# A change to a kernel

A Trainium2 kernel in raw Bass. Each change is traced through the code before it is run; then its result is given, and at the end why.

## The inputs

From the reference program:

~~~python
kernel_name = 'mk_flamingo_gated_d1_seqx_r4_3d3011'
~~~

The reference program's inputs, by name, type and shape:

~~~text
x: float32 [4, 512, 512]
ctx_1024: float32 [4, 512, 256]
g_xattn: float32 [1]
g_ffn: float32 [1]
L0_xattn_in_proj_w: float32 [512, 256]
L0_xattn_conv_w: float32 [512, 4]
L0_xattn_conv_b: float32 [512]
L0_xattn_x_proj_w: float32 [48, 512]
L0_xattn_dt_proj_w: float32 [512, 16]
L0_xattn_dt_proj_b: float32 [512]
L0_xattn_A_log: float32 [512, 16]
L0_xattn_D: float32 [512]
L0_ffn_Wr: float32 [32, 512]
L0_ffn_U: float32 [32, 512, 16]
L0_ffn_V: float32 [32, 16, 512]
L0_ffn_attr: float32 [32, 32]
L0_ffn_Wa: float32 [1, 32]
~~~

## The kernel

This version passes the check below. Parts that the changes do not touch are left out, as marked.

~~~python
from contextlib import ExitStack
import concourse.bass as bass
from concourse import mybir
ALU = mybir.AluOpType
ACT = mybir.ActivationFunctionType
F32 = mybir.dt.float32
I32 = mybir.dt.int32
U32 = mybir.dt.uint32
P = 128
Q = 4
EPS = 1e-5
GATE_EPS = 1e-8
RING = 12
DECAYS = 3
BANKS = 3
U_RING = 6
POOL_SETS = [[2, 5], [2, 4, 6], [2, 4, 6], [1, 3, 5, 7]]
def flamingo(nc, x, ctx_t, g_xattn, g_ffn, in_w_t, conv_w, conv_b, x_w_t, dt_w_t, dt_b, a_log, d_skip,
             router_t, u_w, v_w, attr_t, attr_w, out):
    B, L, E = x.shape
    DM = ctx_t.shape[1]
    KD = DM // P
    DR = dt_w_t.shape[0]
    NS = a_log.shape[1]
    S = router_t.shape[1]
    R = u_w.shape[1] // S
    AD = attr_t.shape[0]
    TAPS = conv_w.shape[1]
    BROW = 32
    PAIRS = NS // 2
    TILES = B * Q
    BLOCKS = B * Q
    H = L // 2
    PHASE = [(b, k, 0, L) for b in range(B - 1) for k in range(Q)]
    PHASE += [(B - 1, k, c0, H) for c0 in (0, H) for k in range(Q)]
    F = len(PHASE)
    LAST = F - 1
    SPLIT = Q * (B - 1)
    EARLY = TILES - 2
    assert L == E == Q * P and S * R == Q * P and TAPS == 4 and NS == 16
    def rows_ready(T):
        return Q * (T // Q + 1) if T < EARLY else F
    def pool_pairs(b):
        return POOL_SETS[b]
    def pe_pairs(b):
        return [p for p in range(PAIRS) if p not in POOL_SETS[b]]
    def by_act(b, p):
        return b > 0 and p == pe_pairs(b)[-1]
    def on_pool(f, n):
        return n // 2 in POOL_SETS[PHASE[f][0]]
    def on_dve(f, n):
        return f == 0 and n < 2
    PE_TILES = [(f, n) for f in range(F) for n in range(NS) if not on_pool(f, n) and not on_dve(f, n)]
    POOL_TILES = [(f, p) for f in range(F) for p in pool_pairs(PHASE[f][0])]
    DIAGONALS = [(0, p) for p in pe_pairs(0)[1:] + [0]]
    DIAGONALS += [(b, p) for b in range(1, B) for p in pe_pairs(b) if not by_act(b, p)]
    by_pe = {tile: i for i, tile in enumerate(PE_TILES)}
    by_pool = {tile: i for i, tile in enumerate(POOL_TILES)}
    PE_LAST = dict(PE_TILES)
    def position(tile):
        return NS * tile[0] + tile[1]
    def first_phase(b):
        return PHASE.index((b, 0, 0, L if b + 1 < B else H))
    STATS = {}
    for T in range(EARLY):
        STATS.setdefault(rows_ready(T) + (0, 0, 1, 2)[T % Q] if rows_ready(T) < F else rows_ready(T), []).append(T)
    TURN = {}
    def pass_through(kind, i):
        TURN[kind, i] = len(TURN)
    pass_through("b", 0)
# ... lines 71 to 84 left out
    HELD = {11: [0, 1], 12: [2, 3], 13: [4, 5], 14: [6], 15: [7]}
    with ExitStack() as ctx:
        def sb(name, shape, dt=F32):
            return ctx.enter_context(nc.sbuf_tensor(name, shape, dt))
        def psum(name, shape):
            return ctx.enter_context(nc.psum_tensor(name, shape, F32))
        def sem(name):
            return ctx.enter_context(nc.semaphore(name))
# ... lines 93 to 108 left out
        v_sb = sb("v_sb", [P, Q, E])
# ... lines 110 to 123 left out
        c_bc = sb("c_bc", [P, NS, L])
# ... lines 125 to 128 left out
        state = sb("state", [P, RING, L])
# ... lines 130 to 151 left out
        hug = sb("hug", [P, S * R])
        hug_t = sb("hug_t", [P, Q, P])
        ot = sb("ot", [P, E])
        out_rows = out.rearrange("b l e -> (b l) e")
        at_sb = hug[0:AD, 0:S]
        wa_wide = hug[0:AD, P:2 * P]
        bc_rows = nc.dram_tensor("bc_rows", [B * 2 * NS, L], F32).ap()
        p_s = [psum(f"p_s{i}", [P, L]) for i in range(BANKS)]
        p_y = psum("p_y", [P, Q, P])
        p_v = psum("p_v", [P, E])
        p_f = psum("p_f", [P, E])
        p_pr = psum("p_pr", [P, L])
# ... lines 164 to 174 left out
        s_cbc = [sem(f"c_broadcast{i}") for i in range(PAIRS)]
        s_out = sem("out_stored")
# ... lines 177 to 189 left out
        pe_v = sem("pe_v")
# ... lines 191 to 194 left out
        ac_turn = sem("act_turn_copied")
# ... lines 196 to 199 left out
        ac_pre = sem("act_residual_placed")
        ac_h = sem("act_h")
        ac_e = sem("act_exp_scores")
        ac_out = sem("act_out")
        ve_tap = sem("dve_taps")
        ve_u = sem("dve_u")
        ve_dl = sem("dve_delta")
        ve_zs = sem("dve_z_statistics")
        ve_du = sem("dve_du")
        ve_dbu = sem("dve_dbu")
        ve_scan = sem("dve_scanned")
        ve_sz = sem("dve_silu_z")
        ve_x2 = sem("dve_gated_y_and_residual")
        ve_fs = sem("dve_residual_statistics")
        ve_top = sem("dve_top")
        ve_g = sem("dve_gates")
        ve_hug = sem("dve_gated_hu")
        po_diag = sem("pool_diagonals")
# ... lines 218 to 220 left out
        po_cs = sem("pool_c_times_state")
# ... lines 222 to 224 left out
        def conv_bank(q):
            return bank_open[q] if q < 5 else p_pr
        def conv_v(q):
            return x2[:, q // Q, q % Q, :] if q < 5 else vsp[:, :]
        def close_place(T, which):
            return c_bc[:, Q * which + T % Q, :]
        def h_of(T):
            return h[:, :] if T < EARLY else close_place(T, 0)
        def ht_of(T):
            return h_t[:, :, :] if T < EARLY else close_place(T, 1).rearrange("p (k m) -> p k m", m=P)
        def hug_of(T):
            return hug[:, :] if T < EARLY else close_place(T, 2)
        def hugt_of(T):
            return hug_t[:, :, :] if T < EARLY else close_place(T, 3).rearrange("p (k m) -> p k m", m=P)
        def ot_of(T):
            return ot[:, :] if T < EARLY else state[:, T % Q, :]
        p_y_rows = p_y[:, :, :].rearrange("p t m -> p (t m)")
        v_close = {14: p_v, 15: p_f}
        hu_close = {14: p_pr, 15: p_s[0]}
        sc_close = {14: p_s[1], 15: p_y_rows}
        turn_close = {15: p_s[2]}
        def v_bank(T):
            return v_close.get(T, p_v)
        def hu_bank(T):
            return hu_close.get(T, p_f)
        def sc_bank(T):
            return sc_close.get(T, p_f)
        def turn_bank(kind, i):
            if kind in ("h", "hug") and i in turn_close:
                return turn_close[i][:, :].rearrange("p (t m) -> p t m", m=P)
            return p_tr
        def x2_of(T):
            return x2[:, T // Q % 2, T % Q, :]
        def slot(g):
            return state[:, g % RING, :]
        def diagonals_of(p):
            return pair_b[:, p, :].rearrange("p (n t m) -> p n t m", n=2, m=P)
        def rows_of_b(p):
            return pair_b[:, p, :].rearrange("p (n l) -> p n l", n=2)
        def broadcasts_of_b(b, p):
            return sum(p in pool_pairs(a) for a in range(b + 1)) + (p == 0)
        ZOPS = 6
        FOPS = 3
        GOPS = 9
        def wait_for_du(eng, f):
            if f:
                eng.wait_ge(po_du, f)
            else:
                eng.wait_ge(ve_du, 1)
        block = ctx.enter_context(nc.Block())
        @block.sync
        def _(eng):
            def load_ctx(b):
                eng.dma_start(cx[:, :, :], ctx_t[b].rearrange("(k p) l -> p k l", p=P)).then_inc(s_cx, 16)
            def load_x(b, k):
                eng.dma_start(xs[:, b % 2, k, :], x[b, k * P:(k + 1) * P, :]).then_inc(s_x[b % 2][k], 16)
            def store_bc(b):
                eng.wait_ge(ac_xd, b + 1)
                eng.dma_start(bc_rows[b * 2 * NS:(b + 1) * 2 * NS, :], xd[BROW:BROW + 2 * NS, :]).then_inc(s_cst, 16)
                eng.wait_ge(s_cst, 16 * (b + 1))
            def broadcast(b, row, dest):
                rows = bc_rows[b * 2 * NS + row:b * 2 * NS + row + 2, :].rearrange("a l -> (a l)")
                return eng.dma_start(dest.rearrange("p a l -> p (a l)"), rows.partition_broadcast(P))
            def broadcast_b(b, p):
                if b:
                    before = first_phase(b) - 1
                    if p in pool_pairs(b - 1):
                        eng.wait_ge(po_dbu, by_pool[before, p] + 1)
                    else:
                        eng.wait_ge(pe_dbu, by_pe[before, 2 * p + 1] + 1)
                broadcast(b, 2 * p, rows_of_b(p)).then_inc(s_bbc[p], 16)
            def broadcast_c(b, p):
                if b:
                    eng.wait_ge(po_cs, PAIRS * (Q * b - 1) + p + 1)
                broadcast(b, NS + 2 * p, c_bc[:, 2 * p:2 * p + 2, :]).then_inc(s_cbc[p], 16)
            def store_out(T):
                eng.wait_ge(ac_out, T + 1)
                eng.dma_start(out_rows[T * P:(T + 1) * P, :], ot_of(T)).then_inc(s_out, 16)
            by_rows = in_w_t.rearrange("(k p) e -> p k e", p=P)
            eng.dma_start(w_in[:, :, 0:P], by_rows[:, :, 0:P]).then_inc(s_first, 16)
            load_ctx(0)
            eng.dma_start(w_in[:, :, P:], by_rows[:, :, P:]).then_inc(s_rest, 16)
            eng.dma_start(cw[:, :, :], conv_w.rearrange("(c p) k -> p c k", p=P)).then_inc(s_conv, 16)
            with nc.allow_non_contiguous_dma(reason="one number for each channel"):
# ... lines 309 to 361 left out
                        load_x(b + 1, j)
                if turning:
                    for p in range(4, PAIRS):
                        broadcast_c(b + 1, p)
            for T in range(EARLY, TILES):
                store_out(T)
            eng.wait_ge(s_out, 16 * TILES)
        @block.gpsimd
        def _(eng):
            eng.memset(w_small[:, :, DR:BROW], 0.0).then_inc(po_k, 1)
            eng.memset(ident[:, :], 0.0).then_inc(po_k, 1)
            eng.memset(one_row[:, :], 0.0).then_inc(po_k, 1)
            eng.memset(eps_c[:, :], EPS).then_inc(po_k, 1)
# ... lines 375 to 382 left out
            def diagonals(b, i):
# ... lines 384 to 388 left out
                if i == 0 or b == 0:
                    eng.wait_ge(ac_turn, TURN["b", b] + 1)
                if b:
                    before = first_phase(b) - 1
# ... lines 393 to 401 left out
            def times_u(f):
                b, k, c0, w = PHASE[f]
                eng.wait_ge(ve_dl, f + 1)
                eng.wait_ge(pe_turn, TURN["du", f - 1] + 1)
                eng.wait_ge(po_dbu, by_pool[f, pool_pairs(b)[0]])
                if f == 1:
                    eng.wait_ge(ve_dbu, 2)
                eng.tensor_tensor(du[:, 0:w], delta[:, f % 2, 0:w], u[:, (Q * b + k) % U_RING, c0:c0 + w],
                                  ALU.mult).then_inc(po_du, 1)
            def times_b(f, p):
                b, k, c0, w = PHASE[f]
# ... lines 413 to 415 left out
                if i >= 2:
                    before, q = POOL_TILES[i - 2]
                    eng.wait_ge(ve_scan, NS * before + 2 * q + 2)
                elif i == 1:
                    eng.wait_ge(ve_scan, 2)
                if p == pool_pairs(b)[0]:
                    wait_for_du(eng, f)
                eng.tensor_tensor(dbu[:, i % 2, :, 0:w], du[:, 0:w].unsqueeze(1).to_broadcast([P, 2, w]),
                                  rows_of_b(p)[:, :, c0:c0 + w], ALU.mult).then_inc(po_dbu, 1)
            def times_c(f, p):
                b, k, c0, w = PHASE[f]
                g = NS * f + 2 * p
                eng.wait_ge(ve_scan, g + 2)
                if k == 0:
                    eng.wait_ge(s_cbc[p], 16 * (b + 1))
                pair = state[:, g % RING:g % RING + 2, 0:w]
                if c0 + w < L:
                    eng.tensor_copy(carry[:, k, 2 * p:2 * p + 2], pair[:, :, w - 1]).then_inc(po_carry, 1)
                    eng.wait_ge(po_carry, PAIRS * (f - SPLIT) + p + 1)
                eng.tensor_tensor(pair, pair, c_bc[:, 2 * p:2 * p + 2, c0:c0 + w], ALU.mult).then_inc(po_cs, 1)
            def scale_of_z(b):
                eng.wait_ge(ve_zs, 2 * Q * (b + 1))
# ... lines 438 to 442 left out
                eng.wait_ge(po_zs, ZOPS * b + 2)
                eng.tensor_tensor(zr[:, b % 2, 0, :], zv[:, 1, :], half[:, :], ALU.mult).then_inc(po_zs, 1)
                eng.tensor_tensor(zv[:, 0, :], zv[:, 1, :], minus_half[:, :], ALU.mult).then_inc(po_zs, 1)
                eng.wait_ge(po_zs, ZOPS * b + 4)
                eng.tensor_tensor(zr[:, b % 2, 1, :], zmv[:, :, 0], zv[:, 0, :], ALU.mult).then_inc(po_zs, 1)
                eng.wait_ge(po_zs, ZOPS * b + 5)
                eng.wait_ge(ac_k, 2)
                eng.tensor_scalar(zr[:, b % 2, 2:4, :], zr[:, b % 2, 0:2, :], gx[:, :], None, ALU.mult).then_inc(po_zs, 1)
            def scale_of_f(T):
                i = T % Q
                eng.wait_ge(ve_fs, FOPS * T + 3)
                if T >= Q:
                    eng.wait_ge(ac_h, T - Q + 1)
                eng.tensor_tensor(fr[:, i, 0:1], fmv[:, i, 1:2], minus_half[:, 0:1], ALU.pow).then_inc(po_fs, 1)
                eng.wait_ge(po_fs, 2 * T + 1)
                eng.tensor_scalar(fr[:, i, 1:2], fmv[:, i, 0:1], fr[:, i, 0:1], -1.0, ALU.mult, ALU.mult).then_inc(po_fs, 1)
# ... lines 459 to 520 left out
        def _(eng):
            def in_projection(q):
                b, e = q // Q, q % Q
                eng.wait_ge(s_cx, 16 * (b + 1))
                if q == 1:
                    eng.wait_ge(s_rest, 16)
                if q >= 5:
                    eng.wait_ge(ve_dl, q - 3)
                for k in range(KD):
                    mm = eng.matmul(conv_bank(q)[:, :], w_in[:, k, e * P:(e + 1) * P], cx[:, k, :],
                                    start=(k == 0), stop=(k == KD - 1))
                mm.then_inc(pe_in, 1)
            def small_projection(b, blocks):
                for k in blocks:
                    eng.wait_ge(ve_u, Q * b + Q if b else k + 1)
                    mm = eng.matmul(p_pr[0:BROW + 2 * NS, :], w_small[:, k, :], u[:, (Q * b + k) % U_RING, :],
                                    start=(k == 0), stop=(k == Q - 1))
                if Q - 1 in blocks:
                    mm.then_inc(pe_xd, 1)
            def dt_projection(f):
                b, e, c0, w = PHASE[f]
                eng.wait_ge(ac_xd, b + 1)
                if f:
                    eng.wait_ge(ve_dl, f)
                if f > 1:
                    eng.wait_ge(ve_u, min(f + Q, BLOCKS))
                eng.matmul(p_pr[:, 0:w], w_dt[:, e * P:(e + 1) * P], xd[0:DR + 1, c0:c0 + w],
                           start=True, stop=True).then_inc(pe_dt, 1)
            def bank_free(kind, i):
                if kind in ("h", "hug") and i in turn_close:
                    if kind == "hug":
                        eng.wait_ge(ac_turn, TURN["h", i] + 1)
                    else:
                        eng.wait_ge(ve_scan, NS * F)
                elif kind == "hug" and i == EARLY:
                    eng.wait_ge(ac_turn, TURN["h", i] + 1)
                elif TURN[kind, i]:
                    eng.wait_ge(ac_turn, TURN[kind, i])
            def turn_b(b):
                eng.wait_ge(ac_xd, b + 1)
                bank_free("b", b)
                for t in range(Q):
                    mm = eng.transpose(p_tr[:, t, 0:NS], xd[BROW:BROW + NS, t * P:(t + 1) * P],
                                       ident[BROW:BROW + NS, BROW:BROW + NS])
                mm.then_inc(pe_turn, 1)
            def turn(kind, i, source, blocks=Q):
                bank_free(kind, i)
                for k in range(blocks):
                    mm = eng.transpose(turn_bank(kind, i)[:, k, :], source[:, k * P:(k + 1) * P], ident[:, :])
                mm.then_inc(pe_turn, 1)
            def turn_du(f):
                wait_for_du(eng, f)
                turn("du", f, du[:, :], PHASE[f][3] // P)
            def turn_sz(f):
                eng.wait_ge(ve_sz, f + 1)
                turn("sz", f, zh[:, :], PHASE[f][3] // P)
            def turn_h(T):
                eng.wait_ge(ac_h, T + 1)
                turn("h", T, h_of(T))
            def turn_gated(T):
                eng.wait_ge(ve_hug, T + 1)
                turn("hug", T, hug_of(T))
            def make_dbu(f, n):
# ... lines 584 to 594 left out
                if g >= BANKS:
                    eng.wait_ge(ve_scan, g - BANKS + 1)
                for t in range(w // P):
                    mm = eng.matmul(p_s[g % BANKS][:, t * P:(t + 1) * P], du_t[:, f % 2, t, :], diagonals_of(n // 2)[:, n % 2, c0 // P + t, :],
                                    start=(t == 0), stop=(t == w // P - 1))
                mm.then_inc(pe_dbu, 1)
            def skip(f):
                eng.wait_ge(ac_skip, f + 1)
                if f:
                    eng.wait_ge(ve_x2, 2 * f)
                else:
                    eng.wait_ge(ac_k, 4)
                for t in range(PHASE[f][3] // P):
                    mm = eng.matmul(p_y[:, t, :], skipped[:, t * P:(t + 1) * P], ident[:, :], is_transpose=True,
                                    start=(t == 0), stop=False)
                mm.then_inc(pe_skip, 1)
            def add_y(f, n):
                eng.wait_ge(po_cs, PAIRS * f + n // 2 + 1)
                blocks = PHASE[f][3] // P
                for t in range(blocks):
                    mm = eng.matmul(p_y[:, t, :], slot(NS * f + n)[:, t * P:(t + 1) * P], ident[:, :], is_transpose=True,
                                    start=False, stop=(n == NS - 1 and t == blocks - 1))
                mm.then_inc(pe_y, 1)
            def scores(T):
                eng.wait_ge(ac_turn, TURN["h", T] + 1)
                if T and T < EARLY:
                    eng.wait_ge(ve_hug, T)
                if T == EARLY:
                    eng.wait_ge(ve_scan, NS * F)
                if T > EARLY:
                    eng.wait_ge(ve_x2, 2 * F)
                for k in range(Q):
                    mm = eng.matmul(sc_bank(T)[:, 0:S], ht_of(T)[:, k, :], router[:, k, :], start=(k == 0), stop=(k == Q - 1))
                mm.then_inc(pe_sc, 1)
            def times_u_weights(T, blocks):
                if 0 in blocks:
                    if T < EARLY:
                        eng.wait_ge(ve_g, GOPS * (T + 1))
                    else:
                        eng.wait_ge(ve_hug, EARLY)
                for k in blocks:
                    mm = eng.matmul(hu_bank(T)[:, :], ht_of(T)[:, k, :], u_sb[:, k, :], start=(k == 0), stop=(k == Q - 1))
                if Q - 1 in blocks:
                    mm.then_inc(pe_hu, 1)
            def times_v(T, blocks):
                if 0 in blocks:
                    eng.wait_ge(ac_pre, T + 1)
                    eng.wait_ge(ac_turn, TURN["hug", T] + 1)
                for k in blocks:
                    mm = eng.matmul(v_bank(T)[:, :], hugt_of(T)[:, k, :], v_sb[:, k, :], start=False, stop=(k == Q - 1),
                                    skip_group_check=True)
                if Q - 1 in blocks:
                    mm.then_inc(pe_v, 1)
            eng.wait_ge(s_first, 16)
            for q in range(Q):
                in_projection(q)
            eng.wait_ge(s_second, 16 * 6)
            eng.wait_ge(po_k, 9)
            small_projection(0, range(Q))
            dt_projection(0)
# ... lines 655 to 657 left out
            for f in range(F):
# ... lines 659 to 664 left out
                for n in range(NS):
# ... lines 666 to 673 left out
                    if n == 1:
                        if f == 0:
                            eng.wait_ge(s_w, 16 * 5)
                            eng.wait_ge(ve_k, 3)
                            eng.matmul(p_y_rows[:, 0:S], wa_wide, at_sb, start=True, stop=True).then_inc(pe_k, 1)
                        if turning:
                            small_projection(b + 1, range(0, 2))
# ... lines 681 to 688 left out
                            scores(mid)
                    if n == 3 and tail >= 0:
                        turn_gated(tail)
                    if n == 4 and f < LAST:
                        dt_projection(f + 1)
                    if n == 5 and tail >= 0:
                        times_v(tail, [0, 1])
                    if n == 6:
                        if turning:
                            turn_b(b + 1)
                        if tail >= 0:
                            times_v(tail, [2])
                    if n == 7 and tail >= 0:
                        times_v(tail, [3])
                    if n == 8 and mid >= 0:
                        times_u_weights(mid, [0, 1])
                    if n == 9 and f + 5 < BLOCKS:
                        in_projection(f + 5)
                    if n == 10 and mid >= 0:
# ... lines 708 to 712 left out
                    if n == 15 and Q <= f < EARLY + Q and f % Q:
                        turn_h(f - Q)
            add_y(LAST, 8)
            turn_sz(LAST)
            for n in range(9, NS):
                add_y(LAST, n)
            turn_h(14)
            scores(14)
            turn_h(15)
            scores(15)
            times_u_weights(14, range(Q))
            times_u_weights(15, range(Q))
            turn_gated(14)
            times_v(14, range(Q))
            turn_gated(15)
            times_v(15, range(Q))
        @block.scalar
        def _(eng):
            def conv_first(q):
                eng.wait_ge(pe_in, q + 1)
                if q >= 5:
                    eng.wait_ge(ve_dl, q - 3)
                eng.activation(conv_v(q), conv_bank(q)[:, :], ACT.Identity, bias=cb[:, q % Q:q % Q + 1],
                               scale=cw[:, q % Q, TAPS - 1:TAPS]).then_inc(ac_cv, 1)
            def tanh_v(q):
                eng.wait_ge(ve_tap, 3 * q + 3)
                eng.activation(conv_bank(q)[:, :], conv_v(q), ACT.Tanh).then_inc(ac_th, 1)
            def copy_small(b):
                eng.wait_ge(pe_xd, b + 1)
                if b:
                    eng.wait_ge(pe_dt, Q * b)
                    eng.wait_ge(s_cst, 16 * b)
                    eng.wait_ge(pe_turn, TURN["b", b - 1] + 1)
                eng.activation(xd[:, :], p_pr[0:BROW + 2 * NS, :], ACT.Identity, bias=one_row[:, :]).then_inc(ac_xd, 1)
            def softplus(f, part):
                w = PHASE[f][3]
                sp = vsp[:, 0:w]
# ... lines 750 to 762 left out
            def copy_turn(kind, i, dest):
                eng.wait_ge(pe_turn, TURN[kind, i] + 1)
                blocks = PHASE[i][3] // P if kind in ("du", "sz") else Q
                bank = turn_bank(kind, i)
                eng.activation(dest, bank[:, :, 0:NS] if kind == "b" else bank[:, 0:blocks, :], ACT.Copy).then_inc(ac_turn, 1)
            def copy_b(b):
                if b:
                    if b > 1:
                        eng.wait_ge(ac_diag, 2 * Q * (b - 1))
                    eng.wait_ge(po_diag, DIAGONALS.index((b, pe_pairs(b)[0])))
                copy_turn("b", b, b_t[:, :, :].rearrange("p n t -> p t n"))
            def copy_du(f):
                if f >= 2:
                    eng.wait_ge(pe_dbu, by_pe[f - 2, PE_LAST[f - 2]] + 1)
                copy_turn("du", f, du_t[:, f % 2, 0:PHASE[f][3] // P, :])
# ... lines 778 to 790 left out
            def decay(f, n):
# ... lines 792 to 799 left out
                else:
                    i = by_pe[f, n]
                    if i >= DECAYS:
                        eng.wait_ge(ve_scan, position(PE_TILES[i - DECAYS]) + 1)
                    to = da[:, i % DECAYS, 0:w]
                eng.activation(to, delta[:, f % 2, 0:w], ACT.Exp, scale=a_neg[:, k, n:n + 1]).then_inc(ac_da, 1)
            def skip(f):
                b, k, c0, w = PHASE[f]
                if f:
                    eng.wait_ge(pe_skip, f)
                eng.activation(skipped[:, 0:w], u[:, (Q * b + k) % U_RING, c0:c0 + w], ACT.Copy,
                               scale=dsk[:, k:k + 1]).then_inc(ac_skip, 1)
            def z_part(f, part):
                b, k, c0, w = PHASE[f]
                source = xs[:, b % 2, k, c0:c0 + w]
                if part == 0:
                    eng.wait_ge(po_zs, ZOPS * (b + 1))
                    eng.wait_ge(s_x[b % 2][k], 16 * (b // 2 + 1))
                    if f:
                        eng.wait_ge(pe_turn, TURN["sz", f - 1] + 1)
                    eng.activation(zh[:, 0:w], source, ACT.Identity, bias=zr[:, b % 2, 3, k:k + 1],
                                   scale=zr[:, b % 2, 2, k:k + 1]).then_inc(ac_z, 1)
                else:
                    if f >= 6:
                        eng.wait_ge(ac_out, f - 5)
                    eng.activation(p_v[:, 0:w], source, ACT.Tanh, bias=zr[:, b % 2, 1, k:k + 1],
                                   scale=zr[:, b % 2, 0, k:k + 1]).then_inc(ac_z, 1)
            def copy_sz(f):
                if f:
                    eng.wait_ge(ve_x2, 2 * f)
                copy_turn("sz", f, sz_t[:, 0:PHASE[f][3] // P, :])
            def normed(T):
                eng.wait_ge(po_fs, 2 * T + 2)
                if T and T < EARLY:
                    eng.wait_ge(pe_turn, TURN["h", T - 1] + 1)
                if T == EARLY:
                    eng.wait_ge(po_cs, PAIRS * F)
                eng.activation(h_of(T), x2_of(T), ACT.Identity, bias=fr[:, T % Q, 1:2],
                               scale=fr[:, T % Q, 0:1]).then_inc(ac_h, 1)
            def place_residual(T):
                if T < EARLY:
                    eng.wait_ge(ve_sz, T + 6)
                else:
                    eng.wait_ge(ve_x2, 2 * F)
                eng.activation(v_bank(T)[:, :], x2_of(T), ACT.Copy).then_inc(ac_pre, 1)
            def copy_h(T):
                if T and T < EARLY:
                    eng.wait_ge(pe_hu, T)
                copy_turn("h", T, ht_of(T))
            def exp_scores(T):
                eng.wait_ge(ve_top, 4 * T + 4)
                if T >= Q:
                    eng.wait_ge(ve_g, GOPS * (T - Q + 1))
                eng.activation(sc_bank(T)[:, S:2 * S], sc_bank(T)[:, 0:S], ACT.Exp, bias=nmx[:, T % Q:T % Q + 1],
                               accum_out=z_sum[:, T % Q:T % Q + 1]).then_inc(ac_e, 1)
            def copy_gated(T):
                if T and T < EARLY:
                    eng.wait_ge(pe_v, T)
                copy_turn("hug", T, hugt_of(T))
            def copy_out(T):
                eng.wait_ge(pe_v, T + 1)
                if T and T < EARLY:
                    eng.wait_ge(s_out, 16 * T)
                if T == EARLY:
                    eng.wait_ge(pe_y, NS * F)
                eng.activation(ot_of(T), v_bank(T)[:, :], ACT.Copy).then_inc(ac_out, 1)
            eng.wait_ge(po_k, 6)
            eng.activation(table[:, :], minus_half[:, 0:1], ACT.Exp)
            eng.wait_ge(ve_k, 2)
            conv_first(0)
            for q in range(1, Q):
                conv_first(q)
                tanh_v(q - 1)
# ... lines 873 to 885 left out
            for f in range(F):
# ... lines 887 to 890 left out
                for n in range(NS):
# ... lines 892 to 903 left out
                        normed(mid)
                    if n == (1 if mid % Q else 2) and mid >= 0:
                        copy_h(mid)
                    if n == 3:
                        if f:
                            copy_sz(f - 1)
                        if tail >= 0:
                            place_residual(tail)
                    if n == 5:
                        if tail >= 0:
                            copy_gated(tail)
                        if turning:
                            copy_small(b + 1)
                    if n == 6 and mid >= 0:
                        exp_scores(mid)
                    ahead = 7 if turning else 6
                    if f < LAST and ahead <= n < ahead + 3:
                        softplus(f + 1, n - ahead)
                    if n == 9:
                        skip(f)
                    if n == 10:
                        if tail >= 0:
                            copy_out(tail)
                        if turning:
                            copy_b(b + 1)
                    if n == 12 and f + 5 < BLOCKS:
                        conv_first(f + 5)
                    if n == 13:
# ... lines 932 to 936 left out
                            copy_du(f + 1)
                        if f + 5 < BLOCKS:
                            tanh_v(f + 5)
                        if Q <= f < EARLY + Q and f % Q:
                            normed(f - Q)
            copy_sz(LAST)
            place_residual(14)
            normed(14)
            copy_h(14)
            normed(15)
            copy_h(15)
            exp_scores(14)
            place_residual(15)
            exp_scores(15)
            copy_gated(14)
            copy_gated(15)
            copy_out(14)
            copy_out(15)
        @block.vector
        def _(eng):
            def tap(q, s):
                if s == 1:
                    eng.wait_ge(ac_cv, q + 1)
                else:
                    eng.wait_ge(ve_tap, 3 * q + s - 1)
                eng.scalar_tensor_tensor(out=conv_v(q)[:, s:], in0=conv_bank(q)[:, 0:L - s],
                                         scalar=cw[:, q % Q, TAPS - 1 - s:TAPS - s], in1=conv_v(q)[:, s:],
                                         op0=ALU.mult, op1=ALU.add).then_inc(ve_tap, 1)
            def silu_u(q):
                eng.wait_ge(ac_th, q + 1)
                if q >= U_RING:
                    eng.wait_ge(ac_skip, q - U_RING + 1)
                eng.scalar_tensor_tensor(out=u[:, q % U_RING, :], in0=conv_bank(q)[:, :], scalar=1.0, in1=conv_v(q),
                                         op0=ALU.add, op1=ALU.mult).then_inc(ve_u, 1)
            def combine(f):
                w = PHASE[f][3]
                eng.wait_ge(ac_sp, 3 * f + 3)
                if f >= 2:
                    eng.wait_ge(ac_da, NS * (f - 1))
                    wait_for_du(eng, f - 2)
                eng.scalar_tensor_tensor(out=delta[:, f % 2, 0:w], in0=p_pr[:, 0:w], scalar=0.0, in1=vsp[:, 0:w],
                                         op0=ALU.max, op1=ALU.add).then_inc(ve_dl, 1)
            def z_statistics(q):
                b, k = q // Q, q % Q
                eng.wait_ge(s_x[b % 2][k], 16 * (b // 2 + 1))
                if q:
                    eng.wait_ge(ve_zs, 2 * q)
                eng.bn_stats(zst[:, :], xs[:, b % 2, k, :]).then_inc(ve_zs, 1)
                eng.wait_ge(ve_zs, 2 * q + 1)
                if b:
                    eng.wait_ge(po_zs, ZOPS * b)
                eng.bn_aggr(zmv[:, k, :], zst[:, :]).then_inc(ve_zs, 1)
            def scan(f, n):
# ... lines 990 to 1003 left out
                if g >= RING:
                    eng.wait_ge(pe_y, g - RING + 1)
                first = 0.0
                if c0:
                    eng.wait_ge(po_carry, PAIRS * (f - Q - SPLIT) + n // 2 + 1)
                    first = carry[:, k, n:n + 1]
                eng.tensor_tensor_scan(slot(g)[:, 0:w], decayed, added, first, ALU.mult, ALU.add).then_inc(ve_scan, 1)
            def first_dbu(n):
                if n == 0:
                    eng.wait_ge(s_bbc[0], 16)
                eng.tensor_tensor(dbu[:, 1, n, :], du[:, :], rows_of_b(0)[:, n, :], ALU.mult).then_inc(ve_dbu, 1)
            def silu_z(f):
                w = PHASE[f][3]
                eng.wait_ge(ac_z, 2 * f + 2)
                eng.scalar_tensor_tensor(out=zh[:, 0:w], in0=p_v[:, 0:w], scalar=1.0, in1=zh[:, 0:w], op0=ALU.add,
                                         op1=ALU.mult).then_inc(ve_sz, 1)
            def gate_y(f, part):
                b, k, c0, w = PHASE[f]
                cols, rows, blocks = slice(k * P, (k + 1) * P), slice(c0 // P, (c0 + w) // P), slice(0, w // P)
                if part == 0:
                    eng.wait_ge(pe_y, NS * (f + 1))
                    eng.wait_ge(ac_turn, TURN["sz", f] + 1)
                    eng.tensor_tensor(p_y[:, blocks, :], p_y[:, blocks, :], sz_t[:, blocks, :], ALU.mult).then_inc(ve_x2, 1)
                else:
                    eng.wait_ge(ve_x2, 2 * f + 1)
                    if b >= 2:
                        eng.wait_ge(ac_pre, Q * (b - 1))
                    if k == 0:
                        for j in range(Q):
                            eng.wait_ge(s_x[b % 2][j], 16 * (b // 2 + 1))
                    eng.tensor_tensor(x2[:, b % 2, rows, cols], p_y[:, blocks, :], xs[:, b % 2, rows, cols],
                                      ALU.add).then_inc(ve_x2, 1)
            def f_statistics(T, part):
                i = T % Q
                if part == 0:
                    eng.wait_ge(ve_x2, 2 * rows_ready(T))
                    eng.bn_stats(fst[:, i, :], x2_of(T)).then_inc(ve_fs, 1)
                elif part == 1:
                    eng.wait_ge(ve_fs, FOPS * T + 1)
                    if T >= Q:
                        eng.wait_ge(po_fs, 2 * (T - Q) + 2)
                    eng.bn_aggr(fmv[:, i, :], fst[:, i, :]).then_inc(ve_fs, 1)
                else:
                    eng.wait_ge(ve_fs, FOPS * T + 2)
                    eng.tensor_scalar(fmv[:, i, 1:2], fmv[:, i, 1:2], EPS, None, ALU.add).then_inc(ve_fs, 1)
            def best_two(T, part):
                sc = sc_bank(T)[:, 0:S]
                i = T % Q
                if part == 0:
                    eng.wait_ge(pe_sc, T + 1)
                    eng.max(top[:, i, :], sc).then_inc(ve_top, 1)
                elif part == 1:
                    eng.wait_ge(ve_top, 4 * T + 1)
                    if T >= Q:
                        eng.wait_ge(ac_e, T - Q + 1)
                    eng.tensor_scalar(nmx[:, i:i + 1], top[:, i, 0:1], -1.0, None, ALU.mult).then_inc(ve_top, 1)
                    eng.max_index(top_i[:, i, :], top[:, i, :], sc).then_inc(ve_top, 1)
                else:
                    eng.wait_ge(ve_top, 4 * T + 3)
                    eng.tensor_copy(top_f[:, i, 0:1], top_i[:, i, 0:1])
                    eng.tensor_copy(top_f[:, i, 1:2], top_i[:, i, 1:2]).then_inc(ve_top, 1)
            def gates(T, part):
                i = T % Q
                bank, a = sc_bank(T), ga[:, i, :]
                ex, e1, em = bank[:, S:2 * S], bank[:, 2 * S:3 * S], bank[:, 3 * S:4 * S]
                made = lambda n: eng.wait_ge(ve_g, GOPS * T + n)
                if part == 0:
                    eng.wait_ge(ac_e, T + 1)
                    eng.wait_ge(ve_top, 4 * T + 4)
                    eng.scalar_tensor_tensor(out=e1, in0=iota_f[:, :], scalar=top_f[:, i, 0:1], in1=ex,
                                             op0=ALU.is_equal, op1=ALU.mult).then_inc(ve_g, 1)
                    eng.scalar_tensor_tensor(out=e2[:, i, :], in0=iota_f[:, :], scalar=top_f[:, i, 1:2], in1=ex,
                                             op0=ALU.is_equal, op1=ALU.mult).then_inc(ve_g, 1)
                elif part == 1:
                    made(2)
                    eng.scalar_tensor_tensor(out=em, in0=e1, scalar=1.0, in1=e2[:, i, :], op0=ALU.mult,
                                             op1=ALU.add, accum_out=a[:, 0:1]).then_inc(ve_g, 1)
                elif part == 2:
                    made(3)
                    eng.tensor_scalar(a[:, 1:2], z_sum[:, i:i + 1], GATE_EPS, a[:, 0:1], ALU.mult, ALU.add).then_inc(ve_g, 1)
                    eng.scalar_tensor_tensor(out=gsc[:, i, :], in0=em, scalar=1.0, in1=aw[:, :], op0=ALU.mult,
                                             op1=ALU.mult, accum_out=a[:, 3:4]).then_inc(ve_g, 1)
                    made(4)
                    eng.reciprocal(a[:, 2:3], a[:, 1:2]).then_inc(ve_g, 1)
                elif part == 3:
                    made(6)
                    eng.tensor_scalar(a[:, 4:5], a[:, 3:4], a[:, 2:3], 0.2, ALU.mult, ALU.mult).then_inc(ve_g, 1)
                elif part == 4:
                    made(7)
                    eng.tensor_scalar(a[:, 5:6], a[:, 4:5], 0.9, a[:, 2:3], ALU.add, ALU.mult).then_inc(ve_g, 1)
                else:
                    made(8)
                    eng.tensor_scalar(gw[:, i, :], em, a[:, 5:6], gf[:, :], ALU.mult, ALU.mult).then_inc(ve_g, 1)
            def gate_hu(T):
                eng.wait_ge(pe_hu, T + 1)
                eng.wait_ge(ve_g, GOPS * (T + 1))
                if T and T < EARLY:
                    eng.wait_ge(pe_turn, TURN["hug", T - 1] + 1)
                if T == 0:
                    eng.wait_ge(pe_k, 1)
                eng.tensor_tensor(hug_of(T).rearrange("p (s r) -> p s r", r=R),
                                  hu_bank(T)[:, :].rearrange("p (s r) -> p s r", r=R),
                                  gw[:, T % Q, :].unsqueeze(2).to_broadcast([P, S, R]), ALU.mult).then_inc(ve_hug, 1)
# ... lines 1107 to 1110 left out
            def taps(q):
                for s in range(1, TAPS):
                    tap(q, s)
# ... lines 1114 to 1132 left out
            for f in range(F):
                mid = f - 5 if f - 5 < EARLY else -1
                for n in range(NS):
# ... lines 1136 to 1188 left out
                    if n == 14:
                        for T in stats[1:]:
                            f_statistics(T, 1)
                        silu_z(f)
                        for T in stats[1:]:
                            f_statistics(T, 2)
                    if n == 15 and f + 5 < BLOCKS:
                        silu_u(f + 5)
            gate_y(LAST, 0)
            gate_y(LAST, 1)
            for part in range(3):
                f_statistics(14, part)
            f_statistics(15, 0)
            f_statistics(15, 1)
            f_statistics(15, 2)
            for T in range(EARLY, TILES):
                for part in range(3):
                    best_two(T, part)
                for part in range(6):
                    gates(T, part)
            gate_hu(14)
            gate_hu(15)
def kernel(**inputs):
    import numpy as _np
    import concourse.bacc as _bacc
    from concourse import mybir as _mybir
    from concourse.bass_utils import run_bass_kernel_spmd as _run
    given = {k: _np.asarray(a) for k, a in inputs.items()}
    s, hdim, r = given["L0_ffn_U"].shape
    arrays = {
        "x": given["x"],
        "ctx_t": given["ctx_1024"].transpose(0, 2, 1),
        "g_xattn": given["g_xattn"],
        "g_ffn": given["g_ffn"],
        "in_w_t": given["L0_xattn_in_proj_w"].T,
        "conv_w": given["L0_xattn_conv_w"],
        "conv_b": given["L0_xattn_conv_b"],
        "x_w_t": given["L0_xattn_x_proj_w"].T,
        "dt_w_t": given["L0_xattn_dt_proj_w"].T,
        "dt_b": given["L0_xattn_dt_proj_b"],
        "a_log": given["L0_xattn_A_log"],
        "d_skip": given["L0_xattn_D"],
        "router_t": given["L0_ffn_Wr"].T,
        "u_w": given["L0_ffn_U"].transpose(1, 0, 2).reshape(hdim, s * r),
        "v_w": given["L0_ffn_V"].reshape(s * r, hdim),
        "attr_t": given["L0_ffn_attr"].T,
        "attr_w": given["L0_ffn_Wa"],
    }
    nc = _bacc.Bacc("TRN2", target_bir_lowering=False, num_devices=1)
    maps, args = {}, []
    for name, a in arrays.items():
        a = _np.ascontiguousarray(a)
        maps[f"in_{name}"] = a
        args.append(nc.dram_tensor(f"in_{name}", a.shape, _mybir.dt.from_np(a.dtype), kind="ExternalInput").ap())
    args.append(nc.dram_tensor("out_0", given["x"].shape, _mybir.dt.float32, kind="ExternalOutput").ap())
    flamingo(nc, *args)
    got = _run(nc, [maps], core_ids=[0])
    return got.results[0]["out_0"]
~~~

## The check

Each version is built for the chip and then run in the instruction-level simulator with its race detector on. The run must end, and the outputs must be finite and agree with the reference within bounds. A version can fail by a data race, a semaphore race, a deadlock, NaN or inf, wrong values, a read of memory that it has not written, or a refusal by the build. The simulator fills memory that was never written with NaN and refuses most reads of bytes that still belong to an earlier tile.

## Change 1, to the kernel above

~~~diff
--- before.py
+++ after.py
@@ -61,6 +61,10 @@
         return NS * tile[0] + tile[1]
     def first_phase(b):
         return PHASE.index((b, 0, 0, L if b + 1 < B else H))
+    C_BY_DVE = [(LAST, 4), (LAST, 7)]
+    C_BY_POOL = [(f, p) for f in range(F) for p in range(PAIRS) if (f, p) not in C_BY_DVE]
+    c_by_dve = {pair: i for i, pair in enumerate(C_BY_DVE)}
+    c_by_pool = {pair: i for i, pair in enumerate(C_BY_POOL)}
     STATS = {}
     for T in range(EARLY):
         STATS.setdefault(rows_ready(T) + (0, 0, 1, 2)[T % Q] if rows_ready(T) < F else rows_ready(T), []).append(T)
@@ -208,6 +212,7 @@
         ve_du = sem("dve_du")
         ve_dbu = sem("dve_dbu")
         ve_scan = sem("dve_scanned")
+        ve_cs = sem("dve_c_times_state")
         ve_sz = sem("dve_silu_z")
         ve_x2 = sem("dve_gated_y_and_residual")
         ve_fs = sem("dve_residual_statistics")
@@ -239,7 +244,7 @@
         def ot_of(T):
             return ot[:, :] if T < EARLY else state[:, T % Q, :]
         p_y_rows = p_y[:, :, :].rearrange("p t m -> p (t m)")
-        v_close = {14: p_v, 15: p_f}
+        v_close = {14: p_f, 15: p_v}
         hu_close = {14: p_pr, 15: p_s[0]}
         sc_close = {14: p_s[1], 15: p_y_rows}
         turn_close = {15: p_s[2]}
@@ -295,11 +300,16 @@
                 broadcast(b, 2 * p, rows_of_b(p)).then_inc(s_bbc[p], 16)
             def broadcast_c(b, p):
                 if b:
-                    eng.wait_ge(po_cs, PAIRS * (Q * b - 1) + p + 1)
+                    eng.wait_ge(po_cs, c_by_pool[first_phase(b) - 1, p] + 1)
                 broadcast(b, NS + 2 * p, c_bc[:, 2 * p:2 * p + 2, :]).then_inc(s_cbc[p], 16)
             def store_out(T):
                 eng.wait_ge(ac_out, T + 1)
-                eng.dma_start(out_rows[T * P:(T + 1) * P, :], ot_of(T)).then_inc(s_out, 16)
+                if T < TILES - 1:
+                    eng.dma_start(out_rows[T * P:(T + 1) * P, :], ot_of(T)).then_inc(s_out, 16)
+                else:
+                    eng.dma_start(out_rows[T * P:(T + 1) * P, 0:H], ot_of(T)[:, 0:H]).then_inc(s_out, 16)
+                    eng.wait_ge(ac_out, T + 2)
+                    eng.dma_start(out_rows[T * P:(T + 1) * P, H:E], ot_of(T)[:, H:E]).then_inc(s_out, 16)
             by_rows = in_w_t.rearrange("(k p) e -> p k e", p=P)
             eng.dma_start(w_in[:, :, 0:P], by_rows[:, :, 0:P]).then_inc(s_first, 16)
             load_ctx(0)
@@ -365,7 +375,7 @@
                         broadcast_c(b + 1, p)
             for T in range(EARLY, TILES):
                 store_out(T)
-            eng.wait_ge(s_out, 16 * TILES)
+            eng.wait_ge(s_out, 16 * (TILES + 1))
         @block.gpsimd
         def _(eng):
             eng.memset(w_small[:, :, DR:BROW], 0.0).then_inc(po_k, 1)
@@ -424,6 +434,8 @@
                                   rows_of_b(p)[:, :, c0:c0 + w], ALU.mult).then_inc(po_dbu, 1)
             def times_c(f, p):
                 b, k, c0, w = PHASE[f]
+                if (f, p) in c_by_dve:
+                    return
                 g = NS * f + 2 * p
                 eng.wait_ge(ve_scan, g + 2)
                 if k == 0:
@@ -609,7 +621,10 @@
                                     start=(t == 0), stop=False)
                 mm.then_inc(pe_skip, 1)
             def add_y(f, n):
-                eng.wait_ge(po_cs, PAIRS * f + n // 2 + 1)
+                if (f, n // 2) in c_by_dve:
+                    eng.wait_ge(ve_cs, c_by_dve[f, n // 2] + 1)
+                else:
+                    eng.wait_ge(po_cs, c_by_pool[f, n // 2] + 1)
                 blocks = PHASE[f][3] // P
                 for t in range(blocks):
                     mm = eng.matmul(p_y[:, t, :], slot(NS * f + n)[:, t * P:(t + 1) * P], ident[:, :], is_transpose=True,
@@ -632,6 +647,7 @@
                         eng.wait_ge(ve_g, GOPS * (T + 1))
                     else:
                         eng.wait_ge(ve_hug, EARLY)
+                        eng.wait_ge(ac_turn, TURN["h", T] + 1)
                 for k in blocks:
                     mm = eng.matmul(hu_bank(T)[:, :], ht_of(T)[:, k, :], u_sb[:, k, :], start=(k == 0), stop=(k == Q - 1))
                 if Q - 1 in blocks:
@@ -645,6 +661,14 @@
                                     skip_group_check=True)
                 if Q - 1 in blocks:
                     mm.then_inc(pe_v, 1)
+            def times_v_last(T, cols):
+                if cols.start == 0:
+                    eng.wait_ge(ac_pre, T + 1)
+                    eng.wait_ge(ac_turn, TURN["hug", T] + 1)
+                for k in range(Q):
+                    mm = eng.matmul(v_bank(T)[:, cols], hugt_of(T)[:, k, :], v_sb[:, k, cols], start=False,
+                                    stop=(k == Q - 1), skip_group_check=True)
+                mm.then_inc(pe_v, 1)
             eng.wait_ge(s_first, 16)
             for q in range(Q):
                 in_projection(q)
@@ -692,13 +716,14 @@
                     if n == 4 and f < LAST:
                         dt_projection(f + 1)
                     if n == 5 and tail >= 0:
-                        times_v(tail, [0, 1])
+                        if f < LAST:
+                            times_v(tail, [0, 1])
                     if n == 6:
                         if turning:
                             turn_b(b + 1)
-                        if tail >= 0:
+                        if tail >= 0 and f < LAST:
                             times_v(tail, [2])
-                    if n == 7 and tail >= 0:
+                    if n == 7 and tail >= 0 and f < LAST:
                         times_v(tail, [3])
                     if n == 8 and mid >= 0:
                         times_u_weights(mid, [0, 1])
@@ -716,16 +741,22 @@
             turn_sz(LAST)
             for n in range(9, NS):
                 add_y(LAST, n)
+            times_v(13, [0, 1, 2])
             turn_h(14)
+            times_v(13, [3])
             scores(14)
             turn_h(15)
+            times_u_weights(14, [0, 1])
             scores(15)
-            times_u_weights(14, range(Q))
-            times_u_weights(15, range(Q))
+            times_u_weights(14, [2, 3])
+            times_u_weights(15, [0, 1])
             turn_gated(14)
-            times_v(14, range(Q))
+            times_u_weights(15, [2, 3])
+            times_v(14, [0, 1])
             turn_gated(15)
-            times_v(15, range(Q))
+            times_v(14, [2, 3])
+            times_v_last(15, slice(0, H))
+            times_v_last(15, slice(H, E))
         @block.scalar
         def _(eng):
             def conv_first(q):
@@ -821,7 +852,7 @@
                                    scale=zr[:, b % 2, 2, k:k + 1]).then_inc(ac_z, 1)
                 else:
                     if f >= 6:
-                        eng.wait_ge(ac_out, f - 5)
+                        eng.wait_ge(ac_out, f - 5 if f < LAST else f - 6)
                     eng.activation(p_v[:, 0:w], source, ACT.Tanh, bias=zr[:, b % 2, 1, k:k + 1],
                                    scale=zr[:, b % 2, 0, k:k + 1]).then_inc(ac_z, 1)
             def copy_sz(f):
@@ -833,14 +864,17 @@
                 if T and T < EARLY:
                     eng.wait_ge(pe_turn, TURN["h", T - 1] + 1)
                 if T == EARLY:
-                    eng.wait_ge(po_cs, PAIRS * F)
+                    eng.wait_ge(po_cs, len(C_BY_POOL))
+                    eng.wait_ge(ve_cs, len(C_BY_DVE))
                 eng.activation(h_of(T), x2_of(T), ACT.Identity, bias=fr[:, T % Q, 1:2],
                                scale=fr[:, T % Q, 0:1]).then_inc(ac_h, 1)
             def place_residual(T):
                 if T < EARLY:
-                    eng.wait_ge(ve_sz, T + 6)
+                    eng.wait_ge(ve_sz, T + 6 if T + 7 < F else F)
                 else:
                     eng.wait_ge(ve_x2, 2 * F)
+                if T == TILES - 1:
+                    eng.wait_ge(ac_out, EARLY)
                 eng.activation(v_bank(T)[:, :], x2_of(T), ACT.Copy).then_inc(ac_pre, 1)
             def copy_h(T):
                 if T and T < EARLY:
@@ -863,6 +897,9 @@
                 if T == EARLY:
                     eng.wait_ge(pe_y, NS * F)
                 eng.activation(ot_of(T), v_bank(T)[:, :], ACT.Copy).then_inc(ac_out, 1)
+            def copy_out_last(T, cols):
+                eng.wait_ge(pe_v, T + 1 if cols.start == 0 else T + 2)
+                eng.activation(ot_of(T)[:, cols], v_bank(T)[:, cols], ACT.Copy).then_inc(ac_out, 1)
             eng.wait_ge(po_k, 6)
             eng.activation(table[:, :], minus_half[:, 0:1], ACT.Exp)
             eng.wait_ge(ve_k, 2)
@@ -907,7 +944,7 @@
                     if n == 3:
                         if f:
                             copy_sz(f - 1)
-                        if tail >= 0:
+                        if tail >= 0 and f < LAST:
                             place_residual(tail)
                     if n == 5:
                         if tail >= 0:
@@ -922,7 +959,7 @@
                     if n == 9:
                         skip(f)
                     if n == 10:
-                        if tail >= 0:
+                        if tail >= 0 and f < LAST:
                             copy_out(tail)
                         if turning:
                             copy_b(b + 1)
@@ -940,18 +977,21 @@
                         if Q <= f < EARLY + Q and f % Q:
                             normed(f - Q)
             copy_sz(LAST)
-            place_residual(14)
+            place_residual(13)
             normed(14)
             copy_h(14)
             normed(15)
             copy_h(15)
             exp_scores(14)
+            copy_out(13)
+            place_residual(14)
             place_residual(15)
             exp_scores(15)
             copy_gated(14)
             copy_gated(15)
             copy_out(14)
-            copy_out(15)
+            copy_out_last(15, slice(0, H))
+            copy_out_last(15, slice(H, E))
         @block.vector
         def _(eng):
             def tap(q, s):
@@ -1012,6 +1052,14 @@
                 if n == 0:
                     eng.wait_ge(s_bbc[0], 16)
                 eng.tensor_tensor(dbu[:, 1, n, :], du[:, :], rows_of_b(0)[:, n, :], ALU.mult).then_inc(ve_dbu, 1)
+            def times_c(f, p):
+                b, k, c0, w = PHASE[f]
+                g = NS * f + 2 * p
+                eng.wait_ge(ve_scan, g + 2)
+                if k == 0:
+                    eng.wait_ge(s_cbc[p], 16 * (b + 1))
+                pair = state[:, g % RING:g % RING + 2, 0:w]
+                eng.tensor_tensor(pair, pair, c_bc[:, 2 * p:2 * p + 2, c0:c0 + w], ALU.mult).then_inc(ve_cs, 1)
             def silu_z(f):
                 w = PHASE[f][3]
                 eng.wait_ge(ac_z, 2 * f + 2)
@@ -1192,8 +1240,11 @@
                         silu_z(f)
                         for T in stats[1:]:
                             f_statistics(T, 2)
+                    if n % 2 and n < 15 and (f, (n - 1) // 2) in c_by_dve:
+                        times_c(f, (n - 1) // 2)
                     if n == 15 and f + 5 < BLOCKS:
                         silu_u(f + 5)
+            times_c(LAST, 7)
             gate_y(LAST, 0)
             gate_y(LAST, 1)
             for part in range(3):
@@ -1201,12 +1252,15 @@
             f_statistics(15, 0)
             f_statistics(15, 1)
             f_statistics(15, 2)
-            for T in range(EARLY, TILES):
-                for part in range(3):
-                    best_two(T, part)
-                for part in range(6):
-                    gates(T, part)
+            for part in range(3):
+                best_two(14, part)
+            for part in range(6):
+                gates(14, part)
+            for part in range(3):
+                best_two(15, part)
             gate_hu(14)
+            for part in range(6):
+                gates(15, part)
             gate_hu(15)
 def kernel(**inputs):
     import numpy as _np
~~~

### Trace

1. The hunks in order.
   - New `C_BY_DVE`, `C_BY_POOL` and index maps; new semaphore `ve_cs`.
   - `v_close` swaps p_v and p_f for tiles 14 and 15.
   - `broadcast_c` and Pool's `times_c` use the new indices.
   - `store_out(15)` becomes two half DMAs, and the final `s_out` wait becomes 16*17.
   - PE: `add_y` picks `ve_cs` or `po_cs`; `times_u_weights` gains an `ac_turn` wait; `times_v_last` is new; `times_v(13)` moves past the loop; the tail is reordered.
   - ACT: `z_part`, `normed` and `place_residual` waits change; residual and copy of tile 13 move to the tail; `copy_out_last` is new.
   - DVE: its own `times_c` for pairs (19,4) and (19,7); `best_two(15)` comes before `gate_hu(14)`, `gates(15)` after it.

2. Sizes. B=4 and Q=4 give 12 full phases and 8 half phases: F=20, LAST=19, SPLIT=12, TILES=16, EARLY=14, H=256. `C_BY_POOL` has 158 entries. For f<19 its index is 8f+p as before; in phase 19 pair 5 gets 156 and pair 6 gets 157. `broadcast_c` asks only for phases 3, 7 and 11, so its values are unchanged.

3. Does DVE's `times_c(19,4)` have its scans? g=312, slots 0 and 1; it waits `ve_scan` 314, which is scans n=8 and 9. The guard calls it at n=9. Where the scan is issued within an iteration is left out; n=2p+1 fits a scan in iteration n. Pair 7 has g=318, slots 6 and 7, after the loop, wait 320. All operands are SBUF, one partition base, F32: legal for VectorE.

4. Is the C broadcast ordered before DVE's read? k=3, so `s_cbc` is not waited for here. Pool waited for `s_cbc[p]` at 64 in phase 12, then raised `po_cs`; PE's `add_y` waited for that and raised `pe_y`, which DVE awaited in `gate_y` of phase 12. The chain is closed. The next writers of c_bc are `normed(14)` and what follows, and it waits `po_cs` 158 and `ve_cs` 2. `add_y(19,8)` and `add_y(19,9)` wait `ve_cs` 1; `add_y(19,14)` and `add_y(19,15)` wait 2.

5. p_v around tile 13. `z_part(19)` writes p_v after `ac_out` 13, so tile 12 is already copied out. `silu_z(19)` reads it and makes `ve_sz` 20. `place_residual(13)` has T+7=20, not below F, so it waits `ve_sz` 20. For T=12 the value stays 18. No overwrite of the z data is possible.

6. Does the moved tile 13 deadlock? PE `times_v(13,[0,1,2])` needs `ac_pre` 14; ACT reaches that after `copy_sz(19)`, whose `pe_turn` comes from `turn_sz(LAST)`, earlier on PE. `times_v(13,[3])` follows `turn_h(14)`, which needs `ac_h` 15; `normed(14)` precedes `copy_out(13)` on ACT. `pe_v` 14 then frees `copy_out(13)`. hug_t was filled by `copy_gated(13)` in the loop and tile 14 uses c_bc, so hug_t survives.

7. Tail cycle across DVE. `best_two(15)` needs `pe_sc` 16; `scores(15)` comes before `turn_gated(14)` on PE and needs `copy_h(15)`, which precedes `exp_scores(14)` on ACT. `gates(15)` needs `exp_scores(15)`, after `copy_out(13)` and both residuals; none of those waits on `gate_hu`. `pe_hu` 15 comes from `times_u_weights(14,[2,3])` before `turn_gated(14)`. No cycle.

8. Banks for 14 and 15. `place_residual(14)` writes p_f after `ve_x2` 40; that is later on DVE's queue than `gate_hu(13)`, whose result PE already transposed. p_f's written-bits are all set by the full-width `times_u_weights(13)`. `place_residual(15)` writes p_v after `ac_out` 14, so `copy_out(13)` has finished. p_v's bits stay set, and `start=False` adds to the residual. `times_u_weights(14)` opens p_pr, `scores(15)` uses p_y, `times_u_weights(15)` p_s[0]: separate banks, so the interleaved groups do not clear each other.

9. Semaphore totals. `pe_v`: 14 after tile 13, 15 after 14, then 16 and 17. `ac_out`: 14, 15, 16, 17; `store_out(15)` waits 16, then 17. `s_out`: 17 DMAs, 272. `copy_out(13)` waits `s_out` 208 while store 13 cannot yet be issued, so no later DMA fills that count.

10. The split of tile 15. PE runs
    `times_v_last(15, slice(0, H))`
    `times_v_last(15, slice(H, E))`
    back to back. Only `cols.start == 0` has waits; the second call has none. The first call ends with `pe_v` 16. ACT's `copy_out_last(15, slice(0, H))` waits `pe_v` 16 and reads p_v[:, 0:256]. Meanwhile PE writes p_v[:, 256:512]. Does anything separate them? PE waits on nothing after `pe_v` 16, and ACT waits for 17 only before its second half.

11. Disjoint bytes, but p_v is [128, 512] F32, exactly one 2 KiB bank, and both accesses cover all four quadrants. The Trainium skill, on PSUM, says a TensorE write and a ScalarE read of one bank and quadrant at once raise `PSUM_COLLISION`, disjoint columns included, with no arbitration; the guard must be by bank and quadrant.

12. Could timing hide it? ACT is held by `copy_out(14)` only from `pe_v` 15, while PE does four 256-column F32 matmuls before 16. Then four more follow at once, and ACT's read starts on the same signal. Even were ACT late, no semaphore orders the pair. Before the change, `copy_out(15)` waited for the entire `times_v(15)`, so this overlap is new.

13. Weighing. Index maps, waits, written-bits and queue order close on the printed lines. The one unordered pair is PE's second-half write of p_v against ACT's first-half read, same bank and quadrants, present on every schedule. The forecast is a bank conflict reported as a data race near the end of the run; the remaining doubt is whether the detector judges PSUM by bank or only by bytes.

Verdict before the run: it fails with a data race (chance of passing: 27 in 100).

### Result

The version failed with a data race.

~~~text
PsumBankConflict: PSUM bank conflict (core 0): Activation READ(p_v) and the earlier PE WRITE(p_v) both use PSUM bank 4, partitions 0-31, and nothing orders them: the earlier instruction is PE instruction #2257 and engine Activation is only synchronized with PE instructions through #2253.
Prior Instruction I-4247 :  PE Matmult out=[dt.float32@p_v_set+256:[[512, 128], [1, 256]]] in=[dt.float32@v_sb_set+1792:[[2048, 128], [1, 256]], dt.float32@c_bc_set+8064:[[8192, 128], [1, 128]]] start_tensor_calc=False stop_tensor_calc=True tile_size=(128, 128) tile_position=(0, 0)  update:S[pe_v]++1
Current Instruction I-5737 : ACT Activation wait:S[pe_v]>=16 out=[dt.float32@state_set+1536:[[6144, 128], [1, 256]]] in=[dt.float32@p_v_set:[[512, 128], [1, 256]], 0, 1, 0] func=ActivationFunctionType.Copy  update:S[act_out]++1
~~~

## Trying a fix

Steps 10 and 11 found this: I-4247, PE #2257, is the second `times_v_last` writing p_v+256, while I-5737 waits only `pe_v` 16; PE is known through #2253. Moving the second half to p_pr, free after `gate_hu(14)`, keeps the overlap.

~~~diff
--- before.py
+++ after.py
@@ -255,4 +255,6 @@
         def sc_bank(T):
             return sc_close.get(T, p_f)
+        def v_half(T, cols):
+            return (v_bank(T) if cols.start == 0 else hu_bank(T - 1))[:, cols]
         def turn_bank(kind, i):
             if kind in ("h", "hug") and i in turn_close:
@@ -663,9 +665,9 @@
                     mm.then_inc(pe_v, 1)
             def times_v_last(T, cols):
+                eng.wait_ge(ac_pre, T + 1 if cols.start == 0 else T + 2)
                 if cols.start == 0:
-                    eng.wait_ge(ac_pre, T + 1)
                     eng.wait_ge(ac_turn, TURN["hug", T] + 1)
                 for k in range(Q):
-                    mm = eng.matmul(v_bank(T)[:, cols], hugt_of(T)[:, k, :], v_sb[:, k, cols], start=False,
+                    mm = eng.matmul(v_half(T, cols), hugt_of(T)[:, k, :], v_sb[:, k, cols], start=False,
                                     stop=(k == Q - 1), skip_group_check=True)
                 mm.then_inc(pe_v, 1)
@@ -898,7 +900,10 @@
                     eng.wait_ge(pe_y, NS * F)
                 eng.activation(ot_of(T), v_bank(T)[:, :], ACT.Copy).then_inc(ac_out, 1)
+            def place_rest(T, cols):
+                eng.wait_ge(ve_hug, T)
+                eng.activation(v_half(T, cols), x2_of(T)[:, cols], ACT.Copy).then_inc(ac_pre, 1)
             def copy_out_last(T, cols):
                 eng.wait_ge(pe_v, T + 1 if cols.start == 0 else T + 2)
-                eng.activation(ot_of(T)[:, cols], v_bank(T)[:, cols], ACT.Copy).then_inc(ac_out, 1)
+                eng.activation(ot_of(T)[:, cols], v_half(T, cols), ACT.Copy).then_inc(ac_out, 1)
             eng.wait_ge(po_k, 6)
             eng.activation(table[:, :], minus_half[:, 0:1], ACT.Exp)
@@ -989,4 +994,5 @@
             exp_scores(15)
             copy_gated(14)
+            place_rest(15, slice(H, E))
             copy_gated(15)
             copy_out(14)
~~~

The first copy reads p_v while PE writes only p_pr. `times_u_weights(14)` set p_pr's written-bits at full width, so `start=False` adds to the residual. `place_rest` waits `ve_hug` 15, which precedes `turn_gated(14)`, so no cycle appears; `ac_pre` then reaches 17, awaited only by the second half. The remaining risk is a fault in the last copy or store that the first one hid; a pass is likely. Chance of passing: 88 in 100.

The patched version passed the check.

The pass confirms that no access was left unordered to the detector and that the outputs agree, though the patched version was not run on a chip. The fault is cured: the second half now has a bank of its own. The half stores and the overlap both stay, at the price of one more ACT activation. `place_residual(15)` still fills `p_v[:, 256:512]`, which nothing reads any more; that is waste, not a fault.

## Why change 1 failed

The deciding rule, in the Trainium skill on PSUM and in the message, is to order the accesses of two engines by bank and quadrant, not by bytes. Before the change `copy_out(15)` waited for the whole product, so nothing was written to its bank during the read. A run on a chip would go wrong when the two overlap: the skill reports `PSUM_COLLISION` and wrong reads, disjoint columns included.

The trace in hindsight. Steps 10 and 11 decided it, and they hold.

The result settles the doubt of step 13, "whether the detector judges PSUM by bank or only by bytes": by bank, with partitions 0-31 named. Step 3 rested on the left-out place of the scan in an iteration, and said so; the patched version keeps that code and passed.

To carry over. When one result is split by columns so that its first half can be copied out early, check whether both halves share a PSUM bank and quadrant; if they do, the early read needs an order against the later matmuls or the second half needs another bank.
